# Attention block: query and key stacks padded to all 128 partitions, probabilities double-buffered by key tile, a single evacuation buffer for the mixed rows

A Trainium2 kernel in raw Bass, reviewed for correctness before it was run.

## The reference

~~~python
import numpy as np
import jax
import jax.numpy as jnp
def _softmax(x, axis=-1):
    return jax.nn.softmax(x, axis=axis)
def _gelu(x):
    return jax.nn.gelu(x, approximate=True)
def _silu(x):
    return jax.nn.silu(x)
def _sigmoid(x):
    return jax.nn.sigmoid(x)
def _layernorm(x, axis=-1, eps=1e-05):
    m = jnp.mean(x, axis=axis, keepdims=True)
    v = jnp.var(x, axis=axis, keepdims=True)
    return (x - m) / jnp.sqrt(v + eps)
def _scatter_add(tgt, idx, src, axis=0):
    return tgt.at[idx].add(src)
def _segment_sum(src, seg, n):
    return jax.ops.segment_sum(src, seg, n)
kernel_name = 'mk_macaron_d1_jaxref_r8_170949'
def setup_inputs(seed: int=0):
    np.random.seed(seed)
    _w = jnp.asarray
    def _L0_attn_setup():
        import jax, jax.numpy as jnp
        import numpy as np
        DIM = 256
        HEADS = 16
        HEAD_DIM = DIM // HEADS
        RANK = 16
        ALPHA = 8.0
        SCALING = ALPHA / RANK
        SCALE = HEAD_DIM ** (-0.5)
        def lora_linear(x, W, b, Bm, Am):
            out = jnp.einsum('bld,od->blo', x, W) + b
            upd = jnp.einsum('blr,or->blo', jnp.einsum('bld,rd->blr', x, Bm), Am)
            return out + SCALING * upd
        def _split(t):
            B, L, D = t.shape
            return t.reshape(B, L, HEADS, HEAD_DIM).transpose(0, 2, 1, 3)
        key = jax.random.key(seed)
        ks = jax.random.split(key, 20)
        B, L = (4, 256)
        x = jax.random.normal(ks[0], (B, L, DIM), dtype=jnp.float32)
        s = 0.02
        inp = {'x': x}
        for i, name in enumerate(['q', 'k', 'v', 'o']):
            inp[f'W{name}'] = jax.random.normal(ks[1 + 4 * i], (DIM, DIM), jnp.float32) * s
            inp[f'b{name}'] = jax.random.normal(ks[2 + 4 * i], (DIM,), jnp.float32) * s
            inp[f'B{name}'] = jax.random.normal(ks[3 + 4 * i], (RANK, DIM), jnp.float32) * s
            inp[f'A{name}'] = jax.random.uniform(ks[4 + 4 * i], (DIM, RANK), jnp.float32, -0.1, 0.1)
        return inp
    _L0_attn_in = _L0_attn_setup()
    def _L0_ffn_setup():
        import jax, jax.numpy as jnp
        import numpy as np
        HIDDEN = 256
        INTER = 1024
        RETRIEVAL = 128
        NUM_EXPERTS = 512
        NUM_KEYS = 64
        TOP_K = 8
        B, S = (4, 256)
        key = jax.random.key(seed)
        ks = jax.random.split(key, 8)
        sc = 0.02
        return {'hidden_states': jax.random.normal(ks[0], (B, S, HIDDEN), jnp.float32), 'W_q': jax.random.normal(ks[1], (HIDDEN, RETRIEVAL), jnp.float32) * sc, 'keys': jax.random.normal(ks[2], (2, RETRIEVAL // 2, NUM_KEYS), jnp.float32) * sc, 'down_embed': jax.random.normal(ks[3], (NUM_EXPERTS, HIDDEN), jnp.float32) * sc, 'up_embed': jax.random.normal(ks[4], (NUM_EXPERTS, HIDDEN), jnp.float32) * sc, 'gate_w': jax.random.normal(ks[5], (HIDDEN, INTER), jnp.float32) * sc, 'up_w': jax.random.normal(ks[6], (HIDDEN, INTER), jnp.float32) * sc, 'down_w': jax.random.normal(ks[7], (INTER, HIDDEN), jnp.float32) * sc}
    _L0_ffn_in = _L0_ffn_setup()
    _d = {'L0_attn_x': _L0_attn_in['x'], 'L0_attn_Wq': _L0_attn_in['Wq'], 'L0_attn_bq': _L0_attn_in['bq'], 'L0_attn_Bq': _L0_attn_in['Bq'], 'L0_attn_Aq': _L0_attn_in['Aq'], 'L0_attn_Wk': _L0_attn_in['Wk'], 'L0_attn_bk': _L0_attn_in['bk'], 'L0_attn_Bk': _L0_attn_in['Bk'], 'L0_attn_Ak': _L0_attn_in['Ak'], 'L0_attn_Wv': _L0_attn_in['Wv'], 'L0_attn_bv': _L0_attn_in['bv'], 'L0_attn_Bv': _L0_attn_in['Bv'], 'L0_attn_Av': _L0_attn_in['Av'], 'L0_attn_Wo': _L0_attn_in['Wo'], 'L0_attn_bo': _L0_attn_in['bo'], 'L0_attn_Bo': _L0_attn_in['Bo'], 'L0_attn_Ao': _L0_attn_in['Ao'], 'L0_ffn_W_q': _L0_ffn_in['W_q'], 'L0_ffn_keys': _L0_ffn_in['keys'], 'L0_ffn_down_embed': _L0_ffn_in['down_embed'], 'L0_ffn_up_embed': _L0_ffn_in['up_embed'], 'L0_ffn_gate_w': _L0_ffn_in['gate_w'], 'L0_ffn_up_w': _L0_ffn_in['up_w'], 'L0_ffn_down_w': _L0_ffn_in['down_w']}
    _x0 = _d['L0_attn_x']
    _d['L0_attn_x'] = jax.random.normal(jax.random.fold_in(jax.random.key(seed), 1), (2, 1024, 256), dtype=_x0.dtype)
    del _x0
    return _d
def reference(L0_attn_x, L0_attn_Wq, L0_attn_bq, L0_attn_Bq, L0_attn_Aq, L0_attn_Wk, L0_attn_bk, L0_attn_Bk, L0_attn_Ak, L0_attn_Wv, L0_attn_bv, L0_attn_Bv, L0_attn_Av, L0_attn_Wo, L0_attn_bo, L0_attn_Bo, L0_attn_Ao, L0_ffn_W_q, L0_ffn_keys, L0_ffn_down_embed, L0_ffn_up_embed, L0_ffn_gate_w, L0_ffn_up_w, L0_ffn_down_w):
    def _L0_attn_ref(x, Wq, bq, Bq, Aq, Wk, bk, Bk, Ak, Wv, bv, Bv, Av, Wo, bo, Bo, Ao):
        import jax, jax.numpy as jnp
        import numpy as np
        DIM = 256
        HEADS = 16
        HEAD_DIM = DIM // HEADS
        RANK = 16
        ALPHA = 8.0
        SCALING = ALPHA / RANK
        SCALE = HEAD_DIM ** (-0.5)
        def lora_linear(x, W, b, Bm, Am):
            out = jnp.einsum('bld,od->blo', x, W) + b
            upd = jnp.einsum('blr,or->blo', jnp.einsum('bld,rd->blr', x, Bm), Am)
            return out + SCALING * upd
        def _split(t):
            B, L, D = t.shape
            return t.reshape(B, L, HEADS, HEAD_DIM).transpose(0, 2, 1, 3)
        q = _split(lora_linear(x, Wq, bq, Bq, Aq))
        k = _split(lora_linear(x, Wk, bk, Bk, Ak))
        v = _split(lora_linear(x, Wv, bv, Bv, Av))
        scores = jnp.einsum('bhqd,bhkd->bhqk', q, k) * SCALE
        attn = jax.nn.softmax(scores, axis=-1)
        out = jnp.einsum('bhqk,bhkd->bhqd', attn, v)
        B, H, L, hd = out.shape
        out = out.transpose(0, 2, 1, 3).reshape(B, L, H * hd)
        return lora_linear(out, Wo, bo, Bo, Ao)
    def _L0_ffn_ref(hidden_states, W_q, keys, down_embed, up_embed, gate_w, up_w, down_w):
        import jax, jax.numpy as jnp
        import numpy as np
        HIDDEN = 256
        INTER = 1024
        RETRIEVAL = 128
        NUM_EXPERTS = 512
        NUM_KEYS = 64
        TOP_K = 8
        B, S = (4, 256)
        b, s, h = hidden_states.shape
        n = b * s
        queries = (hidden_states @ W_q).reshape(2, n, RETRIEVAL // 2)
        routing = jnp.einsum('tnd,tdk->tnk', queries, keys)
        scores2, idx2 = jax.lax.top_k(routing, TOP_K)
        sx, sy = (scores2[0], scores2[1])
        ix, iy = (idx2[0], idx2[1])
        all_scores = (sx[:, :, None] + sy[:, None, :]).reshape(n, TOP_K * TOP_K)
        all_idx = (ix[:, :, None] * NUM_KEYS + iy[:, None, :]).reshape(n, TOP_K * TOP_K)
        scores, pk = jax.lax.top_k(all_scores, TOP_K)
        indices = jnp.take_along_axis(all_idx, pk, axis=-1)
        de = down_embed[indices]
        ue = up_embed[indices]
        x = hidden_states.reshape(n, h)
        ew = jnp.einsum('nh,nkh->nk', x, de)
        ew = jax.nn.silu(ew) * jax.nn.softmax(scores, axis=-1)
        experts_states = jnp.einsum('nk,nkh->nh', ew, ue).reshape(b, s, h)
        mlp = jax.nn.silu(x @ gate_w) * (x @ up_w) @ down_w
        return mlp.reshape(b, s, h) + experts_states
    x = L0_attn_x
    x = x + 0.5 * _L0_ffn_ref(_layernorm(x, axis=-1), L0_ffn_W_q, L0_ffn_keys, L0_ffn_down_embed, L0_ffn_up_embed, L0_ffn_gate_w, L0_ffn_up_w, L0_ffn_down_w)
    x = x + _L0_attn_ref(_layernorm(x, axis=-1), L0_attn_Wq, L0_attn_bq, L0_attn_Bq, L0_attn_Aq, L0_attn_Wk, L0_attn_bk, L0_attn_Bk, L0_attn_Ak, L0_attn_Wv, L0_attn_bv, L0_attn_Bv, L0_attn_Av, L0_attn_Wo, L0_attn_bo, L0_attn_Bo, L0_attn_Ao)
    x = x + 0.5 * _L0_ffn_ref(_layernorm(x, axis=-1), L0_ffn_W_q, L0_ffn_keys, L0_ffn_down_embed, L0_ffn_up_embed, L0_ffn_gate_w, L0_ffn_up_w, L0_ffn_down_w)
    return x
_drawn_inputs = setup_inputs
def setup_inputs(seed=0):
    import zlib
    import numpy as np
    out = dict(_drawn_inputs(seed))
    spreads = {}
    factors = {'L0_attn_Wq': 8.0,
     'L0_attn_bq': 8.0,
     'L0_attn_Bq': 8.0,
     'L0_attn_Aq': 8.0,
     'L0_attn_Wk': 8.0,
     'L0_attn_bk': 64.0,
     'L0_attn_Bk': 8.0,
     'L0_attn_Ak': 8.0,
     'L0_attn_Wv': 8.0,
     'L0_attn_bv': 8.0,
     'L0_attn_Bv': 8.0,
     'L0_attn_Av': 8.0,
     'L0_attn_Wo': 8.0,
     'L0_attn_bo': 23.312,
     'L0_attn_Bo': 8.0,
     'L0_attn_Ao': 8.0,
     'L0_ffn_W_q': 8.0,
     'L0_ffn_keys': 8.0,
     'L0_ffn_down_embed': 8.0,
     'L0_ffn_up_embed': 8.0}
    for name, (base, spread) in spreads.items():
        noise = np.random.default_rng([zlib.crc32(name.encode()), seed]).standard_normal(out[name].shape)
        drawn = base * np.exp(spread * noise) if base else spread * noise
        out[name] = jnp.asarray(drawn.astype(out[name].dtype))
    for name, factor in factors.items():
        out[name] = (out[name] * factor).astype(out[name].dtype)
    return out
~~~

## The kernel before

This version passed the check below.

Parts that the change does not touch are left out, as marked.

~~~python
from contextlib import ExitStack
import concourse.bass as bass
from concourse import mybir
F32 = mybir.dt.float32
F32R = mybir.dt.float32r
ALU = mybir.AluOpType
ACT = mybir.ActivationFunctionType
AXIS_X = mybir.AxisListType.X
ds = bass.ds
P = 128
BATCH, SEQ, DIM = 2, 1024, 256
TOKENS = BATCH * SEQ
KT = DIM // P
TILES = TOKENS // P
JT = SEQ // P
CHUNK = 512
CHUNKS = TOKENS // CHUNK
CT = CHUNK // P
HEADS, HD, RANK = 16, 16, 16
LORA_SCALE = 8.0 / RANK
SCORE_SCALE = HD ** -0.5
INTER, EXPERTS, KEYS, RETRIEVAL, TOP = 1024, 512, 64, 128, 8
GRID_ROWS = EXPERTS // KEYS
FT = INTER // P
ET = EXPERTS // P
UNITS = FT + ET
EPS = 1e-5
FIRST = 2
# ... lines 29 to 62 left out
def norm_on_vector(v, n, x_sb, rows_evacuation=None):
# ... lines 64 to 80 left out
    with v.Fori(0, JT // 2) as pair:
# ... lines 82 to 93 left out
        if rows_evacuation is not None:
            for par in range(2):
                v.wait_ge(n.rows_done, j0 + par + 1 + FIRST)
                rows_evacuation(v, j0 + par, par)
def norm_on_gpsimd(pool, n, minus_half):
    pool.wait_ge(n.var_done, 7)
    pool.tensor_tensor(n.rstd[:, :], n.var[:, :], minus_half, ALU.pow).then_inc(n.rstd_done, 1)
def norm_on_tensor(pe, n, ident, rows_weights):
    pe.sem_inc(n.turned, FIRST)
    pe.sem_inc(n.rows_done, FIRST)
    with pe.Fori(0, JT // 2) as pair:
        j0 = pair * 2
        for par in range(2):
            pe.wait_ge(n.xn_done, (j0 + par + 1) * BATCH)
            pe.wait_ge(n.lo_done, j0 + par + 1)
            for k in range(KT):
                for b in range(BATCH):
                    turned = pe.transpose(n.turned_ps[:, par, k, b, :], n.xn[:, par, b, k * P:(k + 1) * P], ident)
            turned.then_inc(n.turned, 1)
        for par in range(2):
# ... lines 114 to 121 left out
def norm_on_scalar(act, n, rows_evacuation=None):
    with act.Fori(0, JT // 2) as pair:
        j0 = pair * 2
        for par in range(2):
            act.wait_ge(n.turned, j0 + par + 1 + FIRST)
            act.wait_ge(n.rows_done, j0 + par + 1)
            act.activation(n.full[:, par, :, :, :], n.turned_ps[:, par, :, :, :], ACT.Copy).then_inc(n.full_done, 1)
            act.activation(n.xhi[:, :, :, ds((j0 + par) * P, P)], n.turned_ps[:, par, :, :, :],
                           ACT.Copy).then_inc(n.hi_done, 1)
        if rows_evacuation is not None:
            for par in range(2):
                act.wait_ge(n.rows_done, j0 + par + 1 + FIRST)
                rows_evacuation(act, j0 + par, par)
def setup_block(nc, outer, sem, dram, keep):
    with ExitStack() as scope:
        def sb(name, shape, dt):
            return scope.enter_context(nc.sbuf_tensor(name, shape, dt))
        wq_rows = sb("wq_rows", [RETRIEVAL // 2, 2, DIM], F32)
        keys_sb = sb("keys_sb", [RETRIEVAL // 2, 2, KEYS], F32)
        fold_ps = scope.enter_context(nc.psum_tensor("fold_ps", [P, KT, 2, 2, KEYS], F32))
# ... lines 142 to 152 left out
        @block.gpsimd
        def _(pool):
            pool.memset(keep["ident"][:, :], 0.0).then_inc(ident_zero, 1)
            pool.memset(keep["minus_half"][:, :], -0.5).then_inc(keep["ident_done"], 1)
            pool.wait_ge(ident_zero, 1)
            pool.affine_select(out=keep["ident"][:, :], in_=keep["ident"][:, :], compare_op=ALU.not_equal,
                               fill=1.0, base=0, pattern=[[-1, P]], channel_multiplier=1
                               ).then_inc(keep["ident_done"], 1)
        @block.tensor
        def _(pe):
            pe.wait_ge(wq_in, 16)
            pe.wait_ge(keys_in, 16)
            for half in range(2):
                for k in range(KT):
                    for t in range(2):
                        fold = pe.matmul(fold_ps[:, k, t, half, :], wq_rows[:, half, k * P:(k + 1) * P],
                                         keys_sb[:, t, :], start=True, stop=True)
            fold.then_inc(folded, 1)
        @block.vector
# ... lines 172 to 174 left out
def ffn_block(nc, sem_of, dram, keep, layer):
    first, store = layer == 0, layer == 1
    x_sb, ident = keep["x"], keep["ident"]
    name = f"ffn{layer}"
    with ExitStack() as scope:
        def sb(n, shape, dt):
            return scope.enter_context(nc.sbuf_tensor(f"{name}_{n}", shape, dt))
        def psum(n, shape, dt):
            return scope.enter_context(nc.psum_tensor(f"{name}_{n}", shape, dt))
# ... lines 184 to 209 left out
        clipped = sb("clipped", [P, 2, 2], F32)
        halves = [sb(f"x{part}", [P, KT, BATCH, SEQ], F32R) for part in ("hi", "lo")]
        part_in = {w: sem(f"{w}_in") for w, _ in parts}
        down_in, up_embed_in = sem("down_in"), sem("up_embed_in")
# ... lines 214 to 218 left out
        grid_done = sem("grid_done")
        mixed = sem("mixed")
        gate_ready, up_ready = sem("gate_ready"), sem("up_ready")
        tanh_done, gated_done, hidden_done = sem("tanh_done"), sem("gated_done"), sem("hidden_done")
        mix_turned, out_ready, x_updated = sem("mix_turned"), sem("out_ready"), sem("x_updated")
        stored = sem("stored")
        with ExitStack() as norm_scope:
            def norm_sb(n, shape, dt):
                return norm_scope.enter_context(nc.sbuf_tensor(n, shape, dt))
            def norm_psum(n, shape, dt):
                return norm_scope.enter_context(nc.psum_tensor(n, shape, dt))
            stage = {w: norm_scope.enter_context(nc.sbuf_tensor(f"{name}_{w}_stage", [P, KT, n], F32))
# ... lines 231 to 241 left out
            @block.gpsimd
            def _(pool):
                norm_on_gpsimd(pool, n, keep["minus_half"][:, :])
            @block.tensor
            def _(pe):
                pe.wait_ge(keep["ident_done"], 2)
                norm_on_tensor(pe, n, ident[:, :],
                               lambda k, b: keep["route_w"][:, k, b, :, :].rearrange("p h k -> p (h k)"))
            @block.scalar
            def _(act):
                act.sem_inc(n.rows_out, FIRST)
                def routes_out(act, j, par):
                    act.activation(routes[:, j, :, :, :],
                                   n.rows_ps[:, par, 0:4 * KEYS].rearrange("p (b h k) -> p b h k", b=2, h=2),
                                   ACT.Copy).then_inc(n.rows_out, 1)
                norm_on_scalar(act, n, routes_out)
                for w, _ in parts:
                    act.wait_ge(part_in[w], 16)
                    act.activation(hi[w][:, :, :], stage[w][:, :, :], ACT.Copy).then_inc(part_hi, 1)
            @block.vector
            def _(v):
# ... lines 263 to 275 left out
        SCORE_STEPS, SCALE_STEPS, MIX_STEPS = 11, 3, 4
# ... lines 277 to 280 left out
        def _(pe):
            pe.wait_ge(part_lo, len(parts))
            with pe.Fori(0, CHUNKS) as c:
# ... lines 284 to 292 left out
                def turn_mix(e):
                    if e >= 2:
                        pe.wait_ge(hidden_done, c * UNITS + FT + e - 1)
                    for jh in range(4):
                        turn = pe.transpose(mix_ps[:, e % 2, jh * P:(jh + 1) * P],
                                            mix[:, jh // 2, jh % 2, e * P:(e + 1) * P], ident[:, :])
                    turn.then_inc(mix_turned, 1)
                expert_product(0)
                expert_product(1)
                pe.wait_ge(mixed, (c + 1) * 2 * MIX_STEPS)
                turn_mix(0)
                turn_mix(1)
# ... lines 305 to 320 left out
        def _(act):
            def fetch_routes(j, jp):
                act.activation(r[:, jp, :, :, :], routes[:, j, :, :, :], ACT.Copy).then_inc(route_in, 1)
            def route_exps(j, jp):
                act.wait_ge(scored, (j + 1) * SCORE_STEPS)
                act.activation(expo[:, jp, :, :, :], below[:, jp, :, :, :], ACT.Exp).then_inc(route_exp, 1)
                act.activation(top_exp[:, jp, :, :], top_below[:, jp, :, :], ACT.Exp).then_inc(route_exp, 1)
            def units(c):
                for u in range(UNITS):
                    act.wait_ge(gate_ready, c * UNITS + u + 1)
                    if u >= 2:
                        act.wait_ge(gated_done, c * UNITS + u - 1)
                    act.activation(tanh[:, u % 2, :], gate_ps[:, u % 2, :], ACT.Tanh, scale=0.5
                                   ).then_inc(tanh_done, 1)
            def route(c):
# ... lines 336 to 344 left out
        @block.gpsimd
        def _(pool):
            with pool.Fori(0, JT // 2) as pair:
                j0 = pair * 2
                for jp in range(2):
                    pool.wait_ge(scaled, (j0 + jp + 1) * SCALE_STEPS)
                    for h in range(2):
                        row = row_exp[:, jp, h, :].unsqueeze(2).broadcast_to([P, GRID_ROWS, KEYS])
                        col = expo[:, jp, 1, h, :].unsqueeze(1).broadcast_to([P, GRID_ROWS, KEYS])
                        pool.tensor_tensor(grid[:, jp, h, :, :], row, col, ALU.mult).then_inc(grid_done, 1)
        @block.vector
        def _(v):
            def score(j, jp):
# ... lines 358 to 381 left out
                v.tensor_tensor(top_below[:, jp, :, :], top[:, jp, :, :],
                                top[:, jp, :, 0:1].broadcast_to([P, 2, TOP]), ALU.subtract).then_inc(scored, 1)
            def scale(j, jp):
                v.wait_ge(route_exp, (j + 1) * 2)
                v.reduce_sum(total[:, jp, :], top_exp[:, jp, :, :], axis=AXIS_X).then_inc(scaled, 1)
# ... lines 387 to 392 left out
            def blend(j, jp):
                v.wait_ge(grid_done, (j + 1) * 2)
                v.wait_ge(scored, (j + 1) * SCORE_STEPS)
                for h in range(2):
                    v.scalar_tensor_tensor(out=mix[:, jp, h, :],
# ... lines 398 to 400 left out
                                           op0=ALU.is_ge, op1=ALU.mult,
                                           accum_out=inside[:, jp, h:h + 1]).then_inc(mixed, 1)
                v.wait_ge(mixed, j * MIX_STEPS + 2)
                v.tensor_scalar(clipped[:, jp, :], inside[:, jp, :], -1.0, 1.0, ALU.mult, ALU.add).then_inc(mixed, 1)
                v.wait_ge(mixed, j * MIX_STEPS + 3)
                v.tensor_tensor(mix[:, jp, :, EXPERTS - 1], mix[:, jp, :, EXPERTS - 1], clipped[:, jp, :],
                                ALU.add).then_inc(mixed, 1)
            def gate_unit(c, u):
                v.wait_ge(tanh_done, c * UNITS + u + 1)
# ... lines 410 to 425 left out
            def update(c, tt):
                v.wait_ge(out_ready, c * CT + tt + 1)
                v.scalar_tensor_tensor(out=x_sb[:, c * CT + tt, :], in0=out_ps[:, tt % 2, 0:DIM], scalar=0.25,
                                       in1=x_sb[:, c * CT + tt, :], op0=ALU.mult, op1=ALU.add
                                       ).then_inc(x_updated, 1)
            for step in (score, scale, blend):
                for jp in range(2):
                    step(jp, jp)
            with v.Fori(0, CHUNKS - 1) as c:
                units(c)
                for tt, step in enumerate((score, scale, blend)):
                    if step is blend:
                        v.wait_ge(mix_turned, (c + 1) * ET)
# ... lines 439 to 453 left out
def project_block(nc, sem, dram, keep, attn):
    x_sb, ident = keep["x"], keep["ident"]
    with ExitStack() as scope:
        def sb(n, shape, dt):
            return scope.enter_context(nc.sbuf_tensor(f"proj_{n}", shape, dt))
        def psum(n, shape, dt):
            return scope.enter_context(nc.psum_tensor(f"proj_{n}", shape, dt))
# ... lines 461 to 465 left out
        bias = {p: sb(f"bias_{p}", [P, KT], F32) for p in wide}
        halves = [sb(f"x{part}", [P, KT, BATCH, SEQ], F32R) for part in ("hi", "lo")]
        n = Norm("proj_norm", sb, psum, sem, halves, DIM)
        stage = {p: sb(f"w{p}_stage", [P, KT, DIM], F32) for p in "qkv"}
# ... lines 470 to 493 left out
        @block.gpsimd
        def _(pool):
            norm_on_gpsimd(pool, n, keep["minus_half"][:, :])
        @block.tensor
        def _(pe):
            for i, p in enumerate("qkv"):
# ... lines 500 to 502 left out
                for k in range(KT):
                    update = pe.matmul(update_ps[:, i % 2, k, :], lora_b[p][:, k * P:(k + 1) * P], lora_a[p][:, :],
                                       start=True, stop=True)
                update.then_inc(update_ready, 1)
            pe.wait_ge(whole_done, 3)
            norm_on_tensor(pe, n, ident[:, :], lambda k, b: w_v[:, k, :])
            pe.wait_ge(w_lo_done, len(wide))
            with pe.Fori(0, CHUNKS) as c:
                tokens = n.token_halves(c)
                for i, p in enumerate(wide):
                    for f in range(KT):
                        at = slice(f * P, (f + 1) * P)
                        pe.wait_ge(qk_lo_done, c * 4 + i * KT + f + 1)
                        product3(pe, qk_ps[:, f, :],
                                 [(w_hi[p][:, k, at], w_lo[p][:, k, at]) for k in range(KT)],
                                 tokens).then_inc(qk_ready, 1)
        @block.scalar
        def _(act):
            norm_on_scalar(act, n)
            act.wait_ge(whole_done, len(wide))
            for i, p in enumerate(wide):
                act.activation(w_hi[p][:, :, :], whole[p][:, :, :], ACT.Copy).then_inc(w_hi_done, 1)
            act.wait_ge(bias_in, 48)
            with act.Fori(0, CHUNKS) as c:
                for i, p in enumerate(wide):
                    for f in range(KT):
                        act.wait_ge(qk_ready, c * 4 + i * KT + f + 1)
                        act.activation(attn[f"{p}_hi"][:, f, ds(c * CHUNK, CHUNK)], qk_ps[:, f, :], ACT.Identity,
                                       bias=bias[p][:, f:f + 1]).then_inc(qk_hi_done, 1)
        @block.vector
        def _(v):
            v.sem_inc(n.lo_done, FIRST)
            v.sem_inc(n.rows_out, FIRST)
            v.sem_inc(qk_lo_done, FIRST)
            for i, p in enumerate("qkv"):
                v.wait_ge(update_ready, i + 1)
                v.scalar_tensor_tensor(out=whole[p][:, :, :], in0=update_ps[:, i % 2, :, :], scalar=LORA_SCALE,
                                       in1=stage[p][:, :, :], op0=ALU.mult, op1=ALU.add).then_inc(whole_done, 1)
            v.wait_ge(bias_in, 48)
            def v_rows_out(v, j, par):
                for b in range(BATCH):
                    out = attn["v"][:, :, b, j, :, :]
                    done = v.tensor_tensor(
                        out, n.rows_ps[:, par, b * DIM:(b + 1) * DIM].rearrange("p (f h d) -> p f h d", f=KT, d=HD),
                        bias_v[:, :].rearrange("p (f h d) -> p f h d", f=KT, d=HD), ALU.add)
                done.then_inc(n.rows_out, 1)
            norm_on_vector(v, n, x_sb, v_rows_out)
            for i, p in enumerate(wide):
                v.wait_ge(w_hi_done, i + 1)
                v.tensor_tensor(w_lo[p][:, :, :], whole[p][:, :, :], w_hi[p][:, :, :].bitcast(F32),
                                ALU.subtract).then_inc(w_lo_done, 1)
            with v.Fori(0, CHUNKS) as c:
                for i, p in enumerate(wide):
                    for f in range(KT):
                        v.wait_ge(qk_hi_done, c * 4 + i * KT + f + 1)
                        at = ds(c * CHUNK, CHUNK)
                        v.scalar_tensor_tensor(out=attn[f"{p}_lo"][:, f, at], in0=qk_ps[:, f, :],
                                               scalar=bias[p][:, f:f + 1], in1=attn[f"{p}_hi"][:, f, at].bitcast(F32),
                                               op0=ALU.add, op1=ALU.subtract).then_inc(qk_lo_done, 1)
def attention_block(nc, sem, attn):
    SLOTS, HALF = 4, SEQ // 2
    ITS = KT * BATCH
    KEY_TILES = SEQ // P
    STRIP = 32
    ROWS = 4 * HD
    MAXES = 2 * KEY_TILES * 2
    STEPS = KEY_TILES * 2
    PROBS = 3
    with ExitStack() as scope:
        def sb(n, shape, dt):
            return scope.enter_context(nc.sbuf_tensor(n, shape, dt))
        def psum(n, shape, dt):
            return scope.enter_context(nc.psum_tensor(n, shape, dt))
        q_stack = [sb(f"q_stack{s}", [ROWS + 1, 2, SEQ], F32R) for s in range(SLOTS)]
        k_stack = [sb(f"k_stack{s}", [ROWS + 1, 2, SEQ], F32R) for s in range(SLOTS)]
        values = [sb(f"values{s}", [P, KEY_TILES, 2, STRIP], F32) for s in range(SLOTS)]
        probs = sb("probs", [P, PROBS, SEQ], F32)
        maxima = sb("maxima", [P, 2, MAXES // 2, 2], F32)
        maximum = sb("maximum", [P, 2, MAXES // 2], F32)
        max_rows = sb("max_rows", [MAXES // 2, 2, P], F32R)
        mixed = sb("mixed_t", [P, 2, HALF], F32)
        inverse = sb("inverse_sum", [P, KEY_TILES // 2, 4], F32)
        score_ps = psum("score_ps", [P, 2, SEQ], F32)
        max_ps = psum("max_ps", [P, 2, HALF], F32)
        mixed_ps = psum("mixed_ps", [P, HALF], F32)
        turn_ps = psum("turn_ps", [P, KEY_TILES // 2, 4, STRIP], F32)
        stacks_in = [sem(f"stacks_in{s}") for s in range(SLOTS)]
        max_in = [sem(f"max_in{s}") for s in range(SLOTS)]
        ones_set = sem("ones_set")
        values_in = sem("values_in")
        tile_scored = sem("tile_scored")
        tile_max = sem("tile_max")
        group_max = sem("group_max")
        max_turned = sem("max_turned")
        max_negated = sem("max_negated")
        scores_ready = sem("scores_ready")
        probs_ready = sem("probs_ready")
        probs_used = sem("probs_used")
        mixed_out = sem("mixed_out")
        mixed_turned = [sem(f"mixed_turned{s}") for s in range(SLOTS)]
        inverted = sem("inverted")
        group_out = sem("group_out")
        block = scope.enter_context(nc.Block())
        @block.sync
        def _(sp):
            with sp.Fori(0, ITS) as it:
                for s in range(SLOTS):
                    sp.wait_ge(mixed_turned[s], it + 1)
                    for stack, parts in ((q_stack[s], ("q_hi", "q_hi", "q_lo", "q_lo")),
                                         (k_stack[s], ("k_hi", "k_lo", "k_hi", "k_lo"))):
                        for i, part in enumerate(parts):
                            source = attn[part][:, :, :].rearrange("p f n -> p (f n)")
                            for j in range(2):
                                at = s * 2 * HD + j * HD
                                sp.dma_start(stack[i * HD:(i + 1) * HD, j, :].bitcast(F32),
                                             source[at:at + HD, ds(it * SEQ, SEQ)].bitcast(F32)).then_inc(stacks_in[s], 16)
        @block.gpsimd
        def _(pool):
            for s in range(SLOTS):
                pool.memset(values[s][:, :, :, :], 0.0).then_inc(ones_set, 1)
                pool.wait_ge(ones_set, 3 * s + 1)
                pool.memset(values[s][:, :, :, HD:HD + 1], 1.0).then_inc(ones_set, 1)
                pool.wait_ge(ones_set, 3 * s + 2)
                pool.memset(k_stack[s][ROWS:ROWS + 1, :, :].bitcast(F32), 1.0).then_inc(ones_set, 1)
                pool.wait_ge(ones_set, 3 * s + 3)
            by_group = attn["v"][:, :, :, :, :, :].rearrange("p f b j h d -> p (f b) j (h d)")
            with pool.Fori(0, ITS) as it:
                for s in range(SLOTS):
                    pool.wait_ge(mixed_turned[s], it + 1)
                    pool.tensor_copy(values[s][:, :, :, 0:HD],
                                     by_group[:, it, :, s * 2 * HD:(s + 1) * 2 * HD]
                                     .rearrange("p j (h d) -> p j h d", d=HD)).then_inc(values_in, 1)
        @block.tensor
        def _(pe):
            ident = attn["ident"]
            def max_scores(group, s, indices):
                for i in indices:
                    j, qt, half = i // 16, i // 2 % KEY_TILES, i % 2
                    if isinstance(group, int) and group * MAXES + i < 2:
                        pass
                    else:
                        pe.wait_ge(tile_max, group * MAXES + i - 1)
                    pe.matmul(max_ps[:, i % 2, :], q_stack[s][0:ROWS, j, qt * P:(qt + 1) * P],
                              k_stack[s][0:ROWS, j, half * HALF:(half + 1) * HALF], start=True, stop=True
                              ).then_inc(tile_scored, 1)
            def turn_group_max(count, par, groups_out):
                pe.wait_ge(group_max, count)
                pe.wait_ge(group_out, groups_out + 1)
                pe.transpose(turn_ps[0:MAXES // 2, :, :, :].rearrange("p a b c -> p (a b c)")[:, 0:P],
                             maximum[:, par, :], ident).then_inc(max_turned, 1)
            def slot(it, s, last):
                group = it * SLOTS + s
                ahead_slot, ahead_it = (s + 2) % SLOTS, it + (s + 2) // SLOTS
                has_ahead = not (last and s + 2 >= SLOTS)
                has_next = not (last and s + 1 >= SLOTS)
                def ahead(step):
                    if has_ahead:
                        max_scores(group + 2, ahead_slot, range(4 * step, 4 * step + 4))
                def score(kt):
                    for j in range(2):
                        n = kt * 2 + j
                        if n >= 2:
                            pe.wait_ge(probs_ready, group * STEPS + n - 1)
                        for half in range(2):
                            at = slice(half * HALF, (half + 1) * HALF)
                            mm = pe.matmul(score_ps[:, j, at], k_stack[s][:, j, kt * P:(kt + 1) * P],
                                           q_stack[s][:, j, at], start=True, stop=True)
                        mm.then_inc(scores_ready, 1)
                def mix(kt):
                    for j in range(2):
                        n = kt * 2 + j
                        pe.wait_ge(probs_ready, group * STEPS + n + 1)
                        if n == 0:
                            pe.wait_ge(mixed_out, group + 1)
                            pe.wait_ge(values_in, group + 1)
                        for half in range(2):
                            strip = (j * 2 + half) * STRIP
                            mm = pe.matmul(mixed_ps[strip:strip + STRIP, :], values[s][:, kt, j, :],
                                           probs[:, n % PROBS, half * HALF:(half + 1) * HALF],
                                           start=(kt == 0), stop=(kt == KEY_TILES - 1),
                                           tile_position=(0, strip))
                        mm.then_inc(probs_used, 1)
                pe.wait_ge(max_in[s], (it + 1) * 16)
                if has_ahead:
                    pe.wait_ge(stacks_in[ahead_slot], (ahead_it + 1) * 256)
                score(0)
                ahead(0)
                for kt in range(1, KEY_TILES):
                    score(kt)
                    if kt == 1 and has_next:
                        turn_group_max(group + 2, (s + 1) % 2, group * 2)
                    if kt < KEY_TILES - 1:
                        ahead(kt)
                    mix(kt - 1)
                mix(KEY_TILES - 1)
                ahead(KEY_TILES - 1)
                pe.wait_ge(mixed_out, group + 2)
                if has_next:
                    pe.wait_ge(max_negated, group + 2)
                else:
                    pe.wait_ge(group_out, group * 2 + 1)
                for qt in range(KEY_TILES // 2):
                    turn = pe.transpose(turn_ps[:, qt, :, :].rearrange("p a b -> p (a b)"),
                                        mixed[:, s % 2, qt * P:(qt + 1) * P], ident)
                turn.then_inc(mixed_turned[s], 1)
            for s in range(SLOTS):
                pe.sem_inc(mixed_turned[s], 1)
            pe.wait_ge(ones_set, 3 * SLOTS)
            pe.wait_ge(stacks_in[0], 256)
            max_scores(0, 0, range(MAXES))
            pe.wait_ge(stacks_in[1], 256)
            max_scores(1, 1, range(4))
            turn_group_max(1, 0, 0)
            max_scores(1, 1, range(4, MAXES))
            with pe.Fori(0, ITS - 1) as it:
                for s in range(SLOTS):
                    slot(it, s, False)
            for s in range(SLOTS):
                slot(ITS - 1, s, True)
        @block.scalar
        def _(act):
            def negate_maxima(count, par, s, max_it):
                act.wait_ge(max_turned, count)
                act.activation(max_rows[:, par, :],
                               turn_ps[0:MAXES // 2, :, :, :].rearrange("p a b c -> p (a b c)")[:, 0:P],
                               ACT.Copy, scale=-1.0).then_inc(max_negated, 1)
                act.wait_ge(max_negated, count)
                act.dma_start(q_stack[s][ROWS:ROWS + 1, :, :].rearrange("o j (t q) -> o (j t) q", q=P).bitcast(F32),
                              max_rows[:, par, :].bitcast(F32)).then_inc(max_in[s], 16)
            def slot(it, s, last):
                group = it * SLOTS + s
                has_next = not (last and s + 1 >= SLOTS)
                for n in range(STEPS):
                    act.wait_ge(scores_ready, group * STEPS + n + 1)
                    if n >= PROBS:
                        act.wait_ge(probs_used, group * STEPS + n - PROBS + 1)
                    act.activation(probs[:, n % PROBS, :], score_ps[:, n % 2, :], ACT.Exp, scale=SCORE_SCALE
                                   ).then_inc(probs_ready, 1)
                    if n == 3 and has_next:
                        negate_maxima(group + 2, (s + 1) % 2, (s + 1) % SLOTS, it)
                act.wait_ge(probs_used, (group + 1) * STEPS)
                act.activation(mixed[:, s % 2, :], mixed_ps[:, :], ACT.Copy).then_inc(mixed_out, 1)
            act.sem_inc(mixed_out, 1)
            negate_maxima(1, 0, 0, 0)
            with act.Fori(0, ITS - 1) as it:
                for s in range(SLOTS):
                    slot(it, s, False)
            for s in range(SLOTS):
                slot(ITS - 1, s, True)
        @block.vector
        def _(v):
            def take_maxima(group, par, indices):
                for i in indices:
                    v.wait_ge(tile_scored, group * MAXES + i + 1)
                    v.reduce_max(maxima[:, par, i // 2, i % 2:i % 2 + 1], max_ps[:, i % 2, :], axis=AXIS_X
                                 ).then_inc(tile_max, 1)
            def close_maxima(group, par):
                v.wait_ge(tile_max, (group + 1) * MAXES)
                v.tensor_tensor(maximum[:, par, :], maxima[:, par, :, 0], maxima[:, par, :, 1], ALU.max
                                ).then_inc(group_max, 1)
            def write_out(it, s):
                group = it * SLOTS + s
                v.wait_ge(mixed_turned[s], it + 2)
                v.reciprocal(inverse[:, :, :], turn_ps[:, :, :, HD]).then_inc(inverted, 1)
                v.wait_ge(inverted, group + 1)
                for j in range(2):
                    at = s * 2 * HD + j * HD
                    v.tensor_tensor(
                        attn["out"][:, it, :, at:at + HD].rearrange("p (half t) d -> p half t d", half=2),
                        turn_ps[:, :, 2 * j:2 * j + 2, 0:HD].rearrange("p t half d -> p half t d"),
                        inverse[:, :, 2 * j:2 * j + 2].rearrange("p t half -> p half t").unsqueeze(3)
                        .broadcast_to([P, 2, KEY_TILES // 2, HD]),
                        ALU.mult).then_inc(group_out, 1)
            def slot(it, s, last):
                group = it * SLOTS + s
                if not (last and s + 2 >= SLOTS):
                    take_maxima(group + 2, s % 2, range(MAXES))
                    close_maxima(group + 2, s % 2)
                write_out(it, s)
            v.sem_inc(group_out, 1)
            for group in range(2):
                take_maxima(group, group, range(MAXES))
                close_maxima(group, group)
            with v.Fori(0, ITS - 1) as it:
                for s in range(SLOTS):
                    slot(it, s, False)
            for s in range(SLOTS):
                slot(ITS - 1, s, True)
def output_block(nc, sem, dram, keep, attn):
    x_sb, ident = keep["x"], keep["ident"]
    with ExitStack() as scope:
        def sb(n, shape, dt):
            return scope.enter_context(nc.sbuf_tensor(f"o_{n}", shape, dt))
        def psum(n, shape, dt):
            return scope.enter_context(nc.psum_tensor(f"o_{n}", shape, dt))
        stage = sb("stage", [P, KT, DIM], F32)
        w_o = sb("w", [P, KT, DIM], F32)
        bias_o = sb("bias", [P, DIM], F32)
        lora_b, lora_a = sb("lora_b", [RANK, DIM], F32), sb("lora_a", [RANK, DIM], F32)
        rows = sb("rows", [P, 2, DIM], F32)
        columns = sb("columns", [P, 2, KT, P], F32)
        biased = sb("biased", [P, 2, DIM], F32)
# ... lines 805 to 823 left out
        def _(pe):
# ... lines 825 to 827 left out
            for k in range(KT):
                update = pe.matmul(update_ps[:, k, :], lora_b[:, k * P:(k + 1) * P], lora_a[:, :],
                                   start=True, stop=True)
            update.then_inc(update_ready, 1)
            pe.wait_ge(whole_done, 1)
            with pe.Fori(0, TILES // 2) as pair:
                for par in range(2):
# ... lines 835 to 837 left out
                    for k in range(KT):
                        turn = pe.transpose(columns_ps[:, par, k * P:(k + 1) * P], rows[:, par, k * P:(k + 1) * P],
                                            ident[:, :])
                    turn.then_inc(turned, 1)
                for par in range(2):
# ... lines 843 to 850 left out
        def _(act):
            act.sem_inc(columns_done, FIRST)
            by_tile = attn["out"][:, :, :, :].rearrange("p (f b) j d -> p f (b j) d", f=KT)
            with act.Fori(0, TILES // 2) as pair:
                for par in range(2):
                    t = pair * 2 + par
                    act.wait_ge(turned, t + 1)
                    act.activation(rows[:, par, :].rearrange("p (f d) -> p f d", f=KT), by_tile[:, :, t, :],
                                   ACT.Copy).then_inc(rows_done, 1)
                for par in range(2):
                    t = pair * 2 + par
                    act.wait_ge(turned, t + 1 + FIRST)
                    act.wait_ge(out_ready, t + 1)
                    act.activation(columns[:, par, :, :].rearrange("p k q -> p (k q)"), columns_ps[:, par, 0:DIM],
                                   ACT.Copy).then_inc(columns_done, 1)
        @block.vector
        def _(v):
# ... lines 868 to 883 left out
def attention(nc, sem, dram, keep):
    with ExitStack() as scope:
        def sb(name, shape, dt):
            return scope.enter_context(nc.sbuf_tensor(name, shape, dt))
        attn = {"ident": keep["ident"][:, :], "out": sb("attn_out", [P, KT * BATCH, JT, P], F32)}
        with ExitStack() as inner:
            for part in ("q_hi", "q_lo", "k_hi", "k_lo"):
                attn[part] = inner.enter_context(nc.sbuf_tensor(part, [P, KT, TOKENS], F32R))
            attn["v"] = inner.enter_context(nc.sbuf_tensor("v_rows", [P, KT, BATCH, JT, HEADS // KT, HD], F32))
# ... lines 893 to 895 left out
def macaron(nc, dram):
    with ExitStack() as outer:
        def sb(name, shape, dt):
            return outer.enter_context(nc.sbuf_tensor(name, shape, dt))
        def sem(name):
            return outer.enter_context(nc.semaphore(name))
        keep = {
            "x": sb("x_sb", [P, TILES, DIM], F32),
            "ident": sb("ident", [P, P], F32),
            "minus_half": sb("minus_half", [P, TILES], F32),
            "route_w": sb("route_w", [P, KT, 2, 2, KEYS], F32),
# ... lines 907 to 913 left out
def kernel(L0_attn_x, L0_attn_Wq, L0_attn_bq, L0_attn_Bq, L0_attn_Aq, L0_attn_Wk, L0_attn_bk, L0_attn_Bk,
# ... lines 915 to 935 left out
    for name, a in laid.items():
        arrays[f"in_{name}"] = a = np.ascontiguousarray(a)
        dram[name] = nc.dram_tensor(f"in_{name}", a.shape, mybir.dt.from_np(a.dtype), kind="ExternalInput").ap()
    dram["out"] = nc.dram_tensor("out", (TOKENS, DIM), F32, kind="ExternalOutput").ap()
    macaron(nc, dram)
    r = run_bass_kernel_spmd(nc, [arrays], core_ids=[0])
    return np.asarray(r.results[0]["out"]).reshape(BATCH, SEQ, DIM)
~~~

## The change

The change makes every score matmul contract over the full 128 partitions. The query and key stacks grow from 65 to 128 rows, and GPSIMD clears the added rows once, before the key row of ones is set. Probabilities move to two buffers of one key tile each (both heads), so the tensor engine waits and signals once per key tile instead of once per head. The evacuated mixed rows use one buffer instead of two, which pays for part of the larger probability buffer.

~~~diff
--- before.py
+++ after.py
@@ -566,22 +566,21 @@
     STRIP = 32
     ROWS = 4 * HD
     MAXES = 2 * KEY_TILES * 2
     STEPS = KEY_TILES * 2
-    PROBS = 3
     with ExitStack() as scope:
         def sb(n, shape, dt):
             return scope.enter_context(nc.sbuf_tensor(n, shape, dt))
         def psum(n, shape, dt):
             return scope.enter_context(nc.psum_tensor(n, shape, dt))
-        q_stack = [sb(f"q_stack{s}", [ROWS + 1, 2, SEQ], F32R) for s in range(SLOTS)]
-        k_stack = [sb(f"k_stack{s}", [ROWS + 1, 2, SEQ], F32R) for s in range(SLOTS)]
+        q_stack = [sb(f"q_stack{s}", [P, 2, SEQ], F32R) for s in range(SLOTS)]
+        k_stack = [sb(f"k_stack{s}", [P, 2, SEQ], F32R) for s in range(SLOTS)]
         values = [sb(f"values{s}", [P, KEY_TILES, 2, STRIP], F32) for s in range(SLOTS)]
-        probs = sb("probs", [P, PROBS, SEQ], F32)
+        probs = sb("probs", [P, 2, 2, SEQ], F32)
         maxima = sb("maxima", [P, 2, MAXES // 2, 2], F32)
         maximum = sb("maximum", [P, 2, MAXES // 2], F32)
         max_rows = sb("max_rows", [MAXES // 2, 2, P], F32R)
-        mixed = sb("mixed_t", [P, 2, HALF], F32)
+        mixed = sb("mixed_t", [P, HALF], F32)
         inverse = sb("inverse_sum", [P, KEY_TILES // 2, 4], F32)
         score_ps = psum("score_ps", [P, 2, SEQ], F32)
         max_ps = psum("max_ps", [P, 2, HALF], F32)
         mixed_ps = psum("mixed_ps", [P, HALF], F32)
@@ -619,13 +618,17 @@
         @block.gpsimd
         def _(pool):
             for s in range(SLOTS):
                 pool.memset(values[s][:, :, :, :], 0.0).then_inc(ones_set, 1)
-                pool.wait_ge(ones_set, 3 * s + 1)
+                pool.wait_ge(ones_set, 5 * s + 1)
                 pool.memset(values[s][:, :, :, HD:HD + 1], 1.0).then_inc(ones_set, 1)
-                pool.wait_ge(ones_set, 3 * s + 2)
+                pool.wait_ge(ones_set, 5 * s + 2)
+                pool.memset(q_stack[s][ROWS:P, :, :].bitcast(F32), 0.0).then_inc(ones_set, 1)
+                pool.wait_ge(ones_set, 5 * s + 3)
+                pool.memset(k_stack[s][ROWS:P, :, :].bitcast(F32), 0.0).then_inc(ones_set, 1)
+                pool.wait_ge(ones_set, 5 * s + 4)
                 pool.memset(k_stack[s][ROWS:ROWS + 1, :, :].bitcast(F32), 1.0).then_inc(ones_set, 1)
-                pool.wait_ge(ones_set, 3 * s + 3)
+                pool.wait_ge(ones_set, 5 * s + 5)
             by_group = attn["v"][:, :, :, :, :, :].rearrange("p f b j h d -> p (f b) j (h d)")
             with pool.Fori(0, ITS) as it:
                 for s in range(SLOTS):
                     pool.wait_ge(mixed_turned[s], it + 1)
@@ -641,10 +644,10 @@
                     if isinstance(group, int) and group * MAXES + i < 2:
                         pass
                     else:
                         pe.wait_ge(tile_max, group * MAXES + i - 1)
-                    pe.matmul(max_ps[:, i % 2, :], q_stack[s][0:ROWS, j, qt * P:(qt + 1) * P],
-                              k_stack[s][0:ROWS, j, half * HALF:(half + 1) * HALF], start=True, stop=True
+                    pe.matmul(max_ps[:, i % 2, :], q_stack[s][:, j, qt * P:(qt + 1) * P],
+                              k_stack[s][:, j, half * HALF:(half + 1) * HALF], start=True, stop=True
                               ).then_inc(tile_scored, 1)
             def turn_group_max(count, par, groups_out):
                 pe.wait_ge(group_max, count)
                 pe.wait_ge(group_out, groups_out + 1)
@@ -668,21 +671,20 @@
                             mm = pe.matmul(score_ps[:, j, at], k_stack[s][:, j, kt * P:(kt + 1) * P],
                                            q_stack[s][:, j, at], start=True, stop=True)
                         mm.then_inc(scores_ready, 1)
                 def mix(kt):
+                    pe.wait_ge(probs_ready, group * STEPS + kt * 2 + 2)
+                    if kt == 0:
+                        pe.wait_ge(mixed_out, group + 1)
+                        pe.wait_ge(values_in, group + 1)
                     for j in range(2):
-                        n = kt * 2 + j
-                        pe.wait_ge(probs_ready, group * STEPS + n + 1)
-                        if n == 0:
-                            pe.wait_ge(mixed_out, group + 1)
-                            pe.wait_ge(values_in, group + 1)
                         for half in range(2):
                             strip = (j * 2 + half) * STRIP
                             mm = pe.matmul(mixed_ps[strip:strip + STRIP, :], values[s][:, kt, j, :],
-                                           probs[:, n % PROBS, half * HALF:(half + 1) * HALF],
+                                           probs[:, kt % 2, j, half * HALF:(half + 1) * HALF],
                                            start=(kt == 0), stop=(kt == KEY_TILES - 1),
                                            tile_position=(0, strip))
-                        mm.then_inc(probs_used, 1)
+                    mm.then_inc(probs_used, 1)
                 pe.wait_ge(max_in[s], (it + 1) * 16)
                 if has_ahead:
                     pe.wait_ge(stacks_in[ahead_slot], (ahead_it + 1) * 256)
                 score(0)
@@ -702,13 +704,13 @@
                 else:
                     pe.wait_ge(group_out, group * 2 + 1)
                 for qt in range(KEY_TILES // 2):
                     turn = pe.transpose(turn_ps[:, qt, :, :].rearrange("p a b -> p (a b)"),
-                                        mixed[:, s % 2, qt * P:(qt + 1) * P], ident)
+                                        mixed[:, qt * P:(qt + 1) * P], ident)
                 turn.then_inc(mixed_turned[s], 1)
             for s in range(SLOTS):
                 pe.sem_inc(mixed_turned[s], 1)
-            pe.wait_ge(ones_set, 3 * SLOTS)
+            pe.wait_ge(ones_set, 5 * SLOTS)
             pe.wait_ge(stacks_in[0], 256)
             max_scores(0, 0, range(MAXES))
             pe.wait_ge(stacks_in[1], 256)
             max_scores(1, 1, range(4))
@@ -733,16 +735,16 @@
                 group = it * SLOTS + s
                 has_next = not (last and s + 1 >= SLOTS)
                 for n in range(STEPS):
                     act.wait_ge(scores_ready, group * STEPS + n + 1)
-                    if n >= PROBS:
-                        act.wait_ge(probs_used, group * STEPS + n - PROBS + 1)
-                    act.activation(probs[:, n % PROBS, :], score_ps[:, n % 2, :], ACT.Exp, scale=SCORE_SCALE
+                    if n >= 4:
+                        act.wait_ge(probs_used, group * KEY_TILES + n // 2 - 1)
+                    act.activation(probs[:, n // 2 % 2, n % 2, :], score_ps[:, n % 2, :], ACT.Exp, scale=SCORE_SCALE
                                    ).then_inc(probs_ready, 1)
                     if n == 3 and has_next:
                         negate_maxima(group + 2, (s + 1) % 2, (s + 1) % SLOTS, it)
-                act.wait_ge(probs_used, (group + 1) * STEPS)
-                act.activation(mixed[:, s % 2, :], mixed_ps[:, :], ACT.Copy).then_inc(mixed_out, 1)
+                act.wait_ge(probs_used, (group + 1) * KEY_TILES)
+                act.activation(mixed[:, :], mixed_ps[:, :], ACT.Copy).then_inc(mixed_out, 1)
             act.sem_inc(mixed_out, 1)
             negate_maxima(1, 0, 0, 0)
             with act.Fori(0, ITS - 1) as it:
                 for s in range(SLOTS):
~~~

## The check

The check is the build for the chip, then a run in the instruction-level simulator with its race detector on. The run must end, and the outputs must be finite and agree with the reference within bounds. The ways it can end:

A. it passes
B. a data race: two accesses to the same memory (SBUF, PSUM or DRAM) that nothing orders, a PSUM bank conflict among them
C. a semaphore race: a wait that different increments can meet, or an increment or clear that is not ordered with a wait and can change what the wait sees
D. deadlock or hang: instructions wait on each other for ever, whether the build finds the cycle, the simulator stops, or the run times out
E. NaN or inf turns up in an output or on the way
F. wrong values: finite, but they differ from the reference by more than the check allows
G. a read of memory that was never written or still holds another tile's data, or an access out of bounds
H. the build refuses the kernel: no space, an operand or instruction that the hardware rules do not allow, or a check of the builder such as low-precision accumulation
I. the chip stops the program with an error

## The review, before the run

**Semaphore counts.** `ones_set` gets five increments per slot. The waits `5 * s + 1` to `5 * s + 5` match, and PE waits for `5 * SLOTS`. `probs_used` now rises by 8 per group. Exp `n=4,5` waits for `group*8+1` (tile 0 mixed) and `n=6,7` for `+2`, which are the tiles that held those slots. For `n<4`, the previous group's closing wait, `(group + 1) * KEY_TILES`, already covers tiles 6 and 7. These counts are safe.

**Deadlock.** PE runs score(0), score(1), mix(0), score(2), mix(1) and so on. Exp 4 needs score(2) and mix(0). Of the exps, mix(0) needs only 0 and 1, and score(2) needs those up to 3. There is no cycle.

**Single `mixed` buffer.** ScalarE overwrites it for group g+1 after `probs_used` reaches `(g+2)*8`. The last of those increments comes from a matmul issued after group g's transposes. The Trainium skill's TensorE page says matmuls complete in program order, so this is ordered. The same argument covers the one increment for four strip matmuls.

**PSUM.** The layout is unchanged: 4+2+1+1 banks. mix(7) still waits for all 16 exps before the next group's score(0) overwrites `score_ps`.

**Space.** Per partition, the visible tensors come to about 117,300 bytes outside this block and 93,632 inside, about 210,900 in all. The Trainium skill's SBUF page gives about 208 KiB usable (212,992). This is tight but fits; 65-row tensors already cost all partitions.

**Unwritten reads.** Rows 65–127 are zero in both stacks. Row 64 of q is zero and row 64 of k is one before the first matmul. Sync DMAs touch only rows 0–63.

**Race on row 64.** `max_scores` now reads the row that ScalarE's DMA writes. For one group, the write follows `tile_max`, `group_max`, `max_turned` and `max_negated`. The next reader of that slot runs after PE's wait on `max_in[s]`. It is ordered, but the content is the problem.

**Least trusted: `max_scores` over all rows.** It used `q_stack[s][0:ROWS, ...]`; it now uses `q_stack[s][:, j, ...]` against `k_stack[s][:, j, ...]`. Row 64 multiplies the key row of ones by whatever q holds there. That is zero only on the slot's first trip. From `it=1` it is the negated maximum of the previous trip, since nothing clears it: the memset runs once and the sync DMAs stop at row 63.

Let m_i be the true row maximum on trip i and r_i the row written.
- r0 = -m0. After that r_i = -(m_i + r_{i-1}), and the largest shifted score is m_i + r_i = -r_{i-1}.
- This is m0 on trip 1, m1-m0 on trip 2 and m0+m2-m1 on trip 3.

Softmax is shift-invariant, so the result stays right only while fp32 Exp stays in range.

**Magnitudes.**
- Normalised x has norm 16. `Wq` at 0.16 gives 2.56 per element. LoRA adds about 0.5 · 0.46 · 10.2 ≈ 2.4, so q and k have a deviation near 3.5.
- A query has norm near 14. Scores over keys deviate by about 48, or 12 after `SCORE_SCALE`. The maximum of 1024 is about 38, with a spread near 10 across queries once the key bias is included.
- Trip 1 therefore exponentiates up to about 80–85, near fp32's limit of 88.7.
- Trip 3 has mean 38 and deviation about 17. Some 0.2% of 8192 rows, around fifteen, pass 88.7.

There Exp gives inf. Inf times the zero columns of `values` gives NaN in `mixed_ps`. The reciprocal of an infinite sum is 0, and 0 times inf is NaN in `attn["out"]`. Underflow is not a concern, since the lowest peaks are near -60.

If no row overflowed, the shift would cancel and the check would pass; the estimate makes that unlikely.

Chances: A 7%, B 3%, C 1%, D 2%, E 78%, F 5%, G 1%, H 3%, I 0%.
Forecast: E

## The result

The version produced NaN or inf.

~~~text
NonfiniteError: dt.float32@score_ps_set:[[2048, 128], [1, 1024]]_acted has 1206 nonfinite elements, 0.92010498046875%
~~~

## The repair

A later version passed the same check. Against the failing version:

~~~diff
--- before.py
+++ after.py
@@ -560,18 +560,19 @@
                                                scalar=bias[p][:, f:f + 1], in1=attn[f"{p}_hi"][:, f, at].bitcast(F32),
                                                op0=ALU.add, op1=ALU.subtract).then_inc(qk_lo_done, 1)
 def attention_block(nc, sem, attn):
     SLOTS, HALF = 4, SEQ // 2
     ITS = KT * BATCH
     KEY_TILES = SEQ // P
     STRIP = 32
     ROWS = 4 * HD
     MAXES = 2 * KEY_TILES * 2
+    STACK_DMAS = 17
     STEPS = KEY_TILES * 2
     with ExitStack() as scope:
         def sb(n, shape, dt):
             return scope.enter_context(nc.sbuf_tensor(n, shape, dt))
         def psum(n, shape, dt):
             return scope.enter_context(nc.psum_tensor(n, shape, dt))
         q_stack = [sb(f"q_stack{s}", [P, 2, SEQ], F32R) for s in range(SLOTS)]
         k_stack = [sb(f"k_stack{s}", [P, 2, SEQ], F32R) for s in range(SLOTS)]
         values = [sb(f"values{s}", [P, KEY_TILES, 2, STRIP], F32) for s in range(SLOTS)]
@@ -598,29 +599,32 @@
         probs_ready = sem("probs_ready")
         probs_used = sem("probs_used")
         mixed_out = sem("mixed_out")
         mixed_turned = [sem(f"mixed_turned{s}") for s in range(SLOTS)]
         inverted = sem("inverted")
         group_out = sem("group_out")
         block = scope.enter_context(nc.Block())
         @block.sync
         def _(sp):
+            sp.wait_ge(ones_set, 5 * SLOTS)
             with sp.Fori(0, ITS) as it:
                 for s in range(SLOTS):
                     sp.wait_ge(mixed_turned[s], it + 1)
                     for stack, parts in ((q_stack[s], ("q_hi", "q_hi", "q_lo", "q_lo")),
                                          (k_stack[s], ("k_hi", "k_lo", "k_hi", "k_lo"))):
                         for i, part in enumerate(parts):
                             source = attn[part][:, :, :].rearrange("p f n -> p (f n)")
                             for j in range(2):
                                 at = s * 2 * HD + j * HD
                                 sp.dma_start(stack[i * HD:(i + 1) * HD, j, :].bitcast(F32),
                                              source[at:at + HD, ds(it * SEQ, SEQ)].bitcast(F32)).then_inc(stacks_in[s], 16)
+                    sp.dma_start(q_stack[s][ROWS:ROWS + 1, :, :].bitcast(F32),
+                                 q_stack[s][ROWS + 1:ROWS + 2, :, :].bitcast(F32)).then_inc(stacks_in[s], 16)
         @block.gpsimd
         def _(pool):
             for s in range(SLOTS):
                 pool.memset(values[s][:, :, :, :], 0.0).then_inc(ones_set, 1)
                 pool.wait_ge(ones_set, 5 * s + 1)
                 pool.memset(values[s][:, :, :, HD:HD + 1], 1.0).then_inc(ones_set, 1)
                 pool.wait_ge(ones_set, 5 * s + 2)
                 pool.memset(q_stack[s][ROWS:P, :, :].bitcast(F32), 0.0).then_inc(ones_set, 1)
                 pool.wait_ge(ones_set, 5 * s + 3)
@@ -680,19 +684,19 @@
                         for half in range(2):
                             strip = (j * 2 + half) * STRIP
                             mm = pe.matmul(mixed_ps[strip:strip + STRIP, :], values[s][:, kt, j, :],
                                            probs[:, kt % 2, j, half * HALF:(half + 1) * HALF],
                                            start=(kt == 0), stop=(kt == KEY_TILES - 1),
                                            tile_position=(0, strip))
                     mm.then_inc(probs_used, 1)
                 pe.wait_ge(max_in[s], (it + 1) * 16)
                 if has_ahead:
-                    pe.wait_ge(stacks_in[ahead_slot], (ahead_it + 1) * 256)
+                    pe.wait_ge(stacks_in[ahead_slot], (ahead_it + 1) * STACK_DMAS * 16)
                 score(0)
                 ahead(0)
                 for kt in range(1, KEY_TILES):
                     score(kt)
                     if kt == 1 and has_next:
                         turn_group_max(group + 2, (s + 1) % 2, group * 2)
                     if kt < KEY_TILES - 1:
                         ahead(kt)
                     mix(kt - 1)
@@ -704,21 +708,21 @@
                 else:
                     pe.wait_ge(group_out, group * 2 + 1)
                 for qt in range(KEY_TILES // 2):
                     turn = pe.transpose(turn_ps[:, qt, :, :].rearrange("p a b -> p (a b)"),
                                         mixed[:, qt * P:(qt + 1) * P], ident)
                 turn.then_inc(mixed_turned[s], 1)
             for s in range(SLOTS):
                 pe.sem_inc(mixed_turned[s], 1)
             pe.wait_ge(ones_set, 5 * SLOTS)
-            pe.wait_ge(stacks_in[0], 256)
+            pe.wait_ge(stacks_in[0], STACK_DMAS * 16)
             max_scores(0, 0, range(MAXES))
-            pe.wait_ge(stacks_in[1], 256)
+            pe.wait_ge(stacks_in[1], STACK_DMAS * 16)
             max_scores(1, 1, range(4))
             turn_group_max(1, 0, 0)
             max_scores(1, 1, range(4, MAXES))
             with pe.Fori(0, ITS - 1) as it:
                 for s in range(SLOTS):
                     slot(it, s, False)
             for s in range(SLOTS):
                 slot(ITS - 1, s, True)
         @block.scalar
~~~

## Which parts matter

Each of these was run through the same check:

- only the part of the repair at lines 618 to 618 (from `@block.gpsimd`) of the failing version: failed with a data race ("RaceCondition: Single-core race (core 0) / READ(q_stack0) without proper synchronization with prior op WRITE(q_stack0) which is Pool instruction #30, but this READ is only synchronized with Pool instructions through #27. The current op is SDMA packets on HWDGE queue of SP (qSPDynamicHW) engines 0,1,2,3,4,5,6,7,8,9,10,11,12,13,14,15 (#39 on engine 0). / Prior Instruction I-1863 :  PL Memset wait:S[ones_set]>=2 out=[dt.float32@q_stack0_set+131072:[[2048, 64], [1, 2048]]] mode=Const constant=0  update:S[ones_set]++1")
- the repair without its part at lines 607 to 607 (from `with sp.Fori(0, ITS) as it:`) of the failing version: failed with a data race ("RaceCondition: Single-core race (core 0) / READ(q_stack0) without proper synchronization with prior op WRITE(q_stack0) which is Pool instruction #30, but this READ is only synchronized with Pool instructions through #27. The current op is SDMA packets on HWDGE queue of SP (qSPDynamicHW) engines 0,1,2,3,4,5,6,7,8,9,10,11,12,13,14,15 (#39 on engine 0). / Prior Instruction I-1863 :  PL Memset wait:S[ones_set]>=2 out=[dt.float32@q_stack0_set+131072:[[2048, 64], [1, 2048]]] mode=Const constant=0  update:S[ones_set]++1")
- the repair without its part at lines 618 to 618 (from `@block.gpsimd`) of the failing version: deadlocked ("DeadlockException: Deadlock detected! / simulate(): machine quiescent with 53 timeline(s) still parked — deadlock: /   core 0 I-1945: parked on DeviceAcquire { device: Engine { engine: PE, component: WAIT_STAGE }, role: OTHER, parts: DeviceParts { mask: 65535, mode: 0 } }")
- the repair without its part at lines 689 to 689 (from `pe.wait_ge(stacks_in[ahead_slot], (ahead_it + 1) * 256)`) of the failing version: failed with a semaphore race ("SemaphoreRace: PE (I-2092) waits for semaphore $162 stacks_in2 >= 256, which can be met by SP (I-1779) (incremented it to 16), SP (I-1786) (incremented it to 32), SP (I-1787) (incremented it to 48), SP (I-1788) (incremented it to 64), SP (I-1791) (incremented it to 80), SP (I-1794) (incremented it to 96), SP (I-1795) (incremented it to 112), SP (I-1796) (incremented it to 128), SP (I-1799) (incremented it to 144), SP (I-1802) (incremented it to 160), SP (I-1805) (incremented it to 176), SP (I-1808) (incremented it to 192), SP (I-1809) (incremented it to ")
- the repair without its part at lines 713 to 715 (from `pe.wait_ge(stacks_in[0], 256)`) of the failing version: failed with a semaphore race ("SemaphoreRace: PE (I-1949) waits for semaphore $160 stacks_in0 >= 256, which can be met by SP (I-1695) (incremented it to 16), SP (I-1702) (incremented it to 32), SP (I-1703) (incremented it to 48), SP (I-1704) (incremented it to 64), SP (I-1707) (incremented it to 80), SP (I-1710) (incremented it to 96), SP (I-1711) (incremented it to 112), SP (I-1712) (incremented it to 128), SP (I-1715) (incremented it to 144), SP (I-1718) (incremented it to 160), SP (I-1721) (incremented it to 176), SP (I-1724) (incremented it to 192), SP (I-1725) (incremented it to ")
- only the part of the repair at lines 569 to 569 (from `STEPS = KEY_TILES * 2`) of the failing version: produced NaN or inf, as before

## Why

**The fault.** `max_scores` used to contract rows `0:ROWS` of both stacks. After the change it contracts `q_stack[s][:, j, qt * P:(qt + 1) * P]` with `k_stack[s][:, j, half * HALF:(half + 1) * HALF]`, which is all 128 rows. Rows 65 to 127 are zero on both sides. Row 64 is not: it is 1.0 in the key stack, and in the query stack it carries the negated maximum that `negate_maxima` sends there by DMA. The score matmuls are meant to use that row; the search for the maximum is not.

Nothing clears row 64 of `q_stack[s]` between trips. GPSIMD zeroes it once, before its loop. The sync DMAs write only `stack[i * HD:(i + 1) * HD, j, :]`, rows 0 to 63. So on a slot's first trip the row is zero and the maximum is right. From the second trip on, the search adds the row left by the trip before.

**The arithmetic.** Let M_i be the true, unscaled maximum for one slot, head and query position on trip i, and r_i the row written.
- r_0 = -M_0, so the largest shifted score on trip 0 is 0, up to rounding.
- On trip 1 the search finds M_1 - M_0, so r_1 = M_0 - M_1 and the shifted peak is M_0.
- On trip 2 the peak is M_1 - M_0, and on trip 3 it is M_2 - M_1 + M_0.

`ACT.Exp` with `scale=SCORE_SCALE` (0.25) leaves fp32's range above about 88.7, which is an unscaled score of about 355. The tool reports the activated form of `score_ps`, 128 by 1024, with 1206 nonfinite elements. 1206 of 131072 is the printed 0.92%. Keys lie on the 128 partitions and queries on the free axis, so at least ten query columns overflowed in that one tile. The run stopped at the Exp output, before any later product.

**The repair.** Its essential line is the seventeenth DMA per slot and trip, which copies row `ROWS + 1` (always zero) over row `ROWS`. It follows `sp.wait_ge(mixed_turned[s], it + 1)`, so the previous trip's score matmuls on that slot are done. PE starts the search only after counting it, and the new maximum is written only after the search. Each r_i is then -M_i again. This cures the fault; it does not merely quiet the check.

The other lines make that DMA safe:
- `sp.wait_ge(ones_set, 5 * SLOTS)` orders its read of row 65 after GPSIMD's memset. PE gives the first `mixed_turned` increments before its own wait on `ones_set`, so they carry no such order. Both runs with the DMA and without this wait ended in the data race on `q_stack0`.
- The waits of `STACK_DMAS * 16` = 272 count all seventeen DMAs. With 256 left at either place, a semaphore race was reported.
- With 272 but without the DMA, the run deadlocked. By the code, PE stands at its wait for 272 on `stacks_in[0]` ahead of its first `max_scores`. Sync has given 256 and reaches, on its second trip, the wait for `mixed_turned[0]` to be 2. The transposes that give that increment come later in PE's code.
- The constant alone changed nothing: the run ended with NaN or inf as before.

The repair leaves the new `probs` buffers, the `probs_used` counts and the single `mixed` buffer as they were, and the check passed with them.

Putting `0:ROWS` back in `max_scores` should also remove the fault, at the price of the full-height contraction (not run).

**Not settled.** The message names no trip, slot or key tile, so whether trip 1 or a later one overflowed first is open. The one run that added the clearing DMA and touched no wait ended in the data race, so no run shows the effect of the clearing by itself on the overflow.

## On a chip

Yes, it would do harm: the wrong shift comes from the kernel's own arithmetic and not from a rule of the checker, so Exp would be driven past fp32's range on a chip as well. This rests on the code; exactly what the chip's Exp returns for a finite input that large is not shown.

## The review in hindsight

The review named the cause and chose the right letter. The deciding step was to ask, at the widened slice, who last wrote row 64: "nothing clears it: the memset runs once and the sync DMAs stop at row 63". It then wrote the recurrence for r_i and saw that softmax hides the wrong shift unless Exp leaves its range, which separates E from both A and F.

The magnitudes came out low for the reported tile. The review expected overflow mainly on trip 3, in "around fifteen" of 8192 rows, or about two query positions in a tile of 1024. The reported tile holds 1206 nonfinite elements, and with 128 keys per query that is at least ten query positions. The estimate was labelled as one, and the forecast needed only that some row overflow.

It also followed the infinity into `mixed_ps` and `attn["out"]`. The simulator objected earlier, at the Exp output, a place the review had also named with "There Exp gives inf".

## What to carry to other kernels

When a matmul operand is widened from a slice to the whole tile, list every row that joins the contraction and show that one side is zero there, and the other written and finite, on every trip, not only after the first memset. A row that the loop itself writes for another matmul needs clearing in the loop before this one reads it, a zero row on the other side, or a place outside the slice. Because softmax cancels a shift common to all of a query's scores, a wrong maximum may show only as overflow or underflow, so follow the shift itself from trip to trip. When the clearing is one more DMA on a counted semaphore, raise every wait on it and order the DMA's source after the write that filled it.
